# First hand-scheduled version of the whole pre-norm graph layer: node pass, edge matmuls with batch norm, run sums and scatter-add

A Trainium2 kernel in raw Bass, reviewed for correctness before it was run.

## The reference

~~~python
import numpy as np
import jax
import jax.numpy as jnp
def _softmax(x, axis=-1):
    return jax.nn.softmax(x, axis=axis)
def _gelu(x):
    return jax.nn.gelu(x, approximate=True)
def _silu(x):
    return jax.nn.silu(x)
def _sigmoid(x):
    return jax.nn.sigmoid(x)
def _layernorm(x, axis=-1, eps=1e-05):
    m = jnp.mean(x, axis=axis, keepdims=True)
    v = jnp.var(x, axis=axis, keepdims=True)
    return (x - m) / jnp.sqrt(v + eps)
def _scatter_add(tgt, idx, src, axis=0):
    return tgt.at[idx].add(src)
def _segment_sum(src, seg, n):
    return jax.ops.segment_sum(src, seg, n)
kernel_name = 'mk_gnn_preln_d1_gnn_r64_5ff5a5'
def setup_inputs(seed: int=0):
    np.random.seed(seed)
    _w = jnp.asarray
    def _rec_inputs():
        import jax
        import jax.numpy as jnp
        _gk = jax.random.key(seed)
        x = -0.0005121 + 1.001 * jax.random.normal(jax.random.fold_in(_gk, 1), (100000, 64), jnp.float32)
        src = jax.random.randint(jax.random.fold_in(_gk, 2), (25000,), 0, 100000, jnp.int32)
        dst = jax.random.randint(jax.random.fold_in(_gk, 3), (25000,), 0, 100000, jnp.int32)
        _o = jnp.argsort(dst, stable=True)
        src = src[_o]
        dst = dst[_o]
        edge_attr_64 = -9.77346e-05 + 0.999888 * jax.random.normal(jax.random.fold_in(_gk, 11), (25000, 64), jnp.float32)
        return (x, src, dst, edge_attr_64)
    x, src, dst, edge_attr_64 = _rec_inputs()
    def _L0_gnn_setup():
        import jax, jax.numpy as jnp
        import numpy as np
        N_ATOMS = 50000
        N_EDGES = 12500
        NODE_DIM = 64
        EDGE_DIM = 64
        FULL_DIM = 2 * NODE_DIM + EDGE_DIM
        BN_EPS = 1e-05
        def _batchnorm(x, gamma, beta):
            mean = jnp.mean(x, axis=0)
            var = jnp.mean(jnp.square(x - mean), axis=0)
            return (x - mean) * jax.lax.rsqrt(var + BN_EPS) * gamma + beta
        key = jax.random.key(seed)
        ks = jax.random.split(key, 8)
        atom_features = jax.random.normal(ks[0], (N_ATOMS, NODE_DIM), dtype=jnp.float32)
        edge_features = jax.random.normal(ks[1], (N_EDGES, EDGE_DIM), dtype=jnp.float32)
        edge_indices = jax.random.randint(ks[2], (N_EDGES, 2), 0, N_ATOMS, dtype=jnp.int64)
        lim = 1.0 / np.sqrt(FULL_DIM)
        W_filter = jax.random.uniform(ks[3], (NODE_DIM, FULL_DIM), jnp.float32, -lim, lim)
        b_filter = jax.random.uniform(ks[4], (NODE_DIM,), jnp.float32, -lim, lim)
        W_core = jax.random.uniform(ks[5], (NODE_DIM, FULL_DIM), jnp.float32, -lim, lim)
        b_core = jax.random.uniform(ks[6], (NODE_DIM,), jnp.float32, -lim, lim)
        gamma_filter = jnp.ones((NODE_DIM,), jnp.float32)
        beta_filter = jnp.zeros((NODE_DIM,), jnp.float32)
        gamma_core = jnp.ones((NODE_DIM,), jnp.float32)
        beta_core = jnp.zeros((NODE_DIM,), jnp.float32)
        return {'atom_features': atom_features, 'edge_features': edge_features, 'W_filter': W_filter, 'b_filter': b_filter, 'gamma_filter': gamma_filter, 'beta_filter': beta_filter, 'W_core': W_core, 'b_core': b_core, 'gamma_core': gamma_core, 'beta_core': beta_core, 'edge_indices': edge_indices}
    _L0_gnn_all = _L0_gnn_setup()
    _L0_gnn_in = {k: v for k, v in _L0_gnn_all.items() if k in ('W_filter', 'b_filter', 'gamma_filter', 'beta_filter', 'W_core', 'b_core', 'gamma_core', 'beta_core')}
    del _L0_gnn_all
    return {'x': x, 'src': src, 'dst': dst, 'edge_attr_64': edge_attr_64, 'L0_gnn_W_filter': _L0_gnn_in['W_filter'], 'L0_gnn_b_filter': _L0_gnn_in['b_filter'], 'L0_gnn_gamma_filter': _L0_gnn_in['gamma_filter'], 'L0_gnn_beta_filter': _L0_gnn_in['beta_filter'], 'L0_gnn_W_core': _L0_gnn_in['W_core'], 'L0_gnn_b_core': _L0_gnn_in['b_core'], 'L0_gnn_gamma_core': _L0_gnn_in['gamma_core'], 'L0_gnn_beta_core': _L0_gnn_in['beta_core']}
def reference(x, src, dst, edge_attr_64, L0_gnn_W_filter, L0_gnn_b_filter, L0_gnn_gamma_filter, L0_gnn_beta_filter, L0_gnn_W_core, L0_gnn_b_core, L0_gnn_gamma_core, L0_gnn_beta_core):
    import jax
    import jax.numpy as jnp
    def _L0_gnn_ref(atom_features, edge_features, W_filter, b_filter, gamma_filter, beta_filter, W_core, b_core, gamma_core, beta_core, edge_indices):
        import jax, jax.numpy as jnp
        import numpy as np
        N_ATOMS = 50000
        N_EDGES = 12500
        NODE_DIM = 64
        EDGE_DIM = 64
        FULL_DIM = 2 * NODE_DIM + EDGE_DIM
        BN_EPS = 1e-05
        def _batchnorm(x, gamma, beta):
            mean = jnp.mean(x, axis=0)
            var = jnp.mean(jnp.square(x - mean), axis=0)
            return (x - mean) * jax.lax.rsqrt(var + BN_EPS) * gamma + beta
        src = edge_indices[:, 0]
        dst = edge_indices[:, 1]
        z = jnp.concatenate([atom_features[dst], atom_features[src], edge_features], axis=1)
        signal = jax.nn.softplus(_batchnorm(z @ W_core.T + b_core, gamma_core, beta_core))
        gate = jax.nn.sigmoid(_batchnorm(z @ W_filter.T + b_filter, gamma_filter, beta_filter))
        message = gate * signal
        nbr_sumed = jax.ops.segment_sum(message, dst, num_segments=atom_features.shape[0])
        return atom_features + nbr_sumed
    edge_index_t = jnp.stack([src, dst], axis=1)
    h = jnp.maximum(_layernorm(x, axis=-1), 0.0)
    x = x + _L0_gnn_ref(h, edge_attr_64, L0_gnn_W_filter, L0_gnn_b_filter, L0_gnn_gamma_filter, L0_gnn_beta_filter, L0_gnn_W_core, L0_gnn_b_core, L0_gnn_gamma_core, L0_gnn_beta_core, edge_index_t)
    return x
_drawn_inputs = setup_inputs
def setup_inputs(seed=0):
    import zlib
    import numpy as np
    out = dict(_drawn_inputs(seed))
    spreads = {'L0_gnn_gamma_filter': (1.0, 0.6),
     'L0_gnn_beta_filter': (0.0, 0.8),
     'L0_gnn_gamma_core': (1.0, 0.6),
     'L0_gnn_beta_core': (0.0, 0.768)}
    factors = {'L0_gnn_b_filter': 8.0, 'L0_gnn_b_core': 8.0}
    for name, (base, spread) in spreads.items():
        noise = np.random.default_rng([zlib.crc32(name.encode()), seed]).standard_normal(out[name].shape)
        drawn = base * np.exp(spread * noise) if base else spread * noise
        out[name] = jnp.asarray(drawn.astype(out[name].dtype))
    for name, factor in factors.items():
        out[name] = (out[name] * factor).astype(out[name].dtype)
    return out
~~~

## The kernel

A first version; none has passed the check yet.

The kernel computes `x + relu(layernorm(x))` for all nodes and adds gated edge messages at their destination rows. One software-pipelined pass over 49 turns normalises 16 node rows per partition together with the gathered endpoint rows of four edge columns, multiplies by both weight matrices, and keeps the pre-activations in SBUF while batch statistics accumulate. A second pass applies batch norm, sigmoid and softplus, and sums runs of equal destination within a partition, so that each such run is added to DRAM once. The last column is combined across partitions, and a data-dependent branch serves unsorted destinations.

~~~python
from contextlib import ExitStack
import concourse.bass as bass
from concourse import mybir
F32 = mybir.dt.float32
I32 = mybir.dt.int32
ALU = mybir.AluOpType
ACT = mybir.ActivationFunctionType
AX_X = mybir.AxisListType.X
P = 128
RING = 4
BIG = float(1 << 20)
LN_EPS = 1e-5
BN_EPS = 1e-5
class Turn:
    def __init__(self, eng, i, j, shift=0, known=None):
        self.eng, self.i, self.j, self.shift, self.known = eng, i, j, shift, {} if known is None else known
        if isinstance(i, int):
            self.i, self.shift = i + shift, 0
    def back(self, n):
        at = self.j - n
        return Turn(self.eng, self.i, at % RING, self.shift + at // RING, self.known)
    def exists(self):
        return not isinstance(self.i, int) or self.i >= 0
    def is_number(self, k):
        return isinstance(self.i, int) and RING * self.i + self.j == k
    def linear(self, scale, add):
        if isinstance(self.i, int):
            return scale * self.i + add
        if (scale, add) not in self.known:
            self.known[scale, add] = self.eng.snap(self.i * scale + add)
        return self.known[scale, add]
    def count(self, unit):
        return self.linear(unit, unit * (self.shift + 1))
    def count_all(self, unit, short=0):
        return self.linear(unit * RING, unit * (RING * self.shift + self.j + 1) - short)
    def at(self, step):
        return self.linear(step * RING, step * (RING * self.shift + self.j))
def wait_turn(eng, semaphore, turn, unit=1, short=0):
    if turn.exists():
        eng.wait_ge(semaphore, turn.count_all(unit, short))
def wait_slot(eng, semaphores, turn, count):
    if turn.exists():
        eng.wait_ge(semaphores[turn.j], turn.count(16 * count))
def run_turns(eng, turns, body):
    for j in range(RING):
        body(Turn(eng, 0, j))
    with eng.Fori(1, turns // RING) as i:
        known = {}
        for j in range(RING):
            body(Turn(eng, i, j, known=known))
    for k in range(turns // RING * RING, turns):
        body(Turn(eng, k // RING, k % RING))
def gnn_layer(nc, x, src, dst, edge_attr, w_filter, b_filter, g_filter, be_filter,
              w_core, b_core, g_core, be_core, out):
    N, D = x.shape
    E = edge_attr.shape[0]
    G = 4
    C = 2 * D
    EDGE_COLS = -(-E // P)
    TURNS = EDGE_COLS // G
    DUP = P * EDGE_COLS - E
    NODE_ROWS = N // P
    REST = N - P * NODE_ROWS
    R = -(-NODE_ROWS // TURNS)
    R_LAST = NODE_ROWS - R * (TURNS - 1)
    ROWS = R + 2 * G
    assert D == 64 and C == P and EDGE_COLS % G == 0 and TURNS % RING == 1 and DUP < EDGE_COLS
    assert 0 < R_LAST <= R and 0 < REST <= P
    PA = (P - 1) // 16 * 16
    CHUNKS = TURNS + 1
    x_rows = x[0:P * NODE_ROWS, :].rearrange("(p r) d -> p r d", p=P)
    out_rows = out[0:P * NODE_ROWS, :].rearrange("(p r) d -> p r d", p=P)
    edge_rows = edge_attr[0:(P - 1) * EDGE_COLS, :].rearrange("(p t) d -> p t d", p=P - 1)
    edge_last = edge_attr[E - EDGE_COLS:E, :].rearrange("(p t) d -> p t d", p=1)
    ctx = ExitStack()
    with ctx:
        def sb(name, shape, dt=F32):
            return ctx.enter_context(nc.sbuf_tensor(name, shape, dt))
        def sem(name):
            return ctx.enter_context(nc.semaphore(name))
        def sems(name):
            return [sem(f"{name}{j}") for j in range(RING)]
        ident = sb("ident", [P, P])
        lower = sb("lower", [P, P])
        ones = sb("ones", [P, P])
        w_cat = sb("w_cat", [P, 2 * D])
        w_edge = sb("w_edge", [P, D])
        wt_nodes = sb("wt_nodes", [P, C])
        wt_edge = sb("wt_edge", [D, C])
        bias = sb("bias", [P, 1])
        gamma = sb("gamma", [P, 1])
        beta = sb("beta", [P, 1])
        ln_eps = sb("ln_eps", [P, 1])
        idx = sb("idx", [P, 2, EDGE_COLS + RING * G], I32)
        gather_idx = sb("gather_idx", [P, RING, 2, G], I32)
        dst_once = sb("dst_once", [P, EDGE_COLS], I32)
        dst_next = sb("dst_next", [P, EDGE_COLS], I32)
        same = sb("same", [P, EDGE_COLS])
        falls = sb("falls", [P, EDGE_COLS])
        dst_f = sb("dst_f", [P, EDGE_COLS])
        goes_now = sb("goes_now", [P, RING, G])
        run_idx = sb("run_idx", [P, EDGE_COLS], I32)
        goes_on = sb("goes_on", [P, EDGE_COLS])
        nfalls = sb("nfalls", [P, 1])
        is_sorted = sb("is_sorted", [P, 1])
        unsorted = sb("unsorted", [P, 1], I32)
        pre = sb("pre", [P, TURNS * G * P])
        xin = sb("xin", [P, RING, ROWS, D])
        xc = sb("xc", [P, 2, ROWS, D])
        sq = sb("sq", [P, ROWS, D])
        xsum = sb("xsum", [P, 2, ROWS])
        var = sb("var", [P, 2, ROWS])
        std = sb("std", [P, 2, ROWS])
        rstd = sb("rstd", [P, 2, ROWS])
        h = sb("h", [P, 2, ROWS, D])
        y = sb("y", [P, 2, R, D])
        edge = sb("edge", [P, RING, G, D])
        zt = sb("zt", [P, 2, G * P])
        et = sb("et", [D, 2, G * P])
        stats = sb("stats", [P, CHUNKS, 6])
        rest = sb("rest", [P, 6, D])
        rest_c = sb("rest_c", [P, 8])
        moments = sb("moments", [P, 2])
        bn = sb("bn", [P, 6])
        an = zt
        spare = h[:].rearrange("p a r d -> p (a r) d")
        e_gate, c_abs, e_core, log1p = (
            spare[:, n * 2 * G:(n + 1) * 2 * G, :].rearrange("p (b g) d -> p b g d", b=2) for n in range(4))
        den = sb("den", [P, G, D])
        gate = sb("gate", [P, G, D])
        signal = sb("signal", [P, G, D])
        msg = sb("msg", [P, G, D])
        run = sb("run", [P, RING, G, D])
        scatter_idx = sb("scatter_idx", [P, RING, G], I32)
        key = sb("key", [P, 1])
        keys = sb("keys", [P, P])
        equal = sb("equal", [P, P])
        earlier = sb("earlier", [P, P])
        repeats = sb("repeats", [P, 2])
        once_idx = sb("once_idx", [P, 1], I32)
        part = sb("part", [P, D])
        total = sb("total", [P, D])
        def banks(name, shape):
            return [ctx.enter_context(nc.psum_tensor(f"{name}{b}", shape, F32)) for b in range(2)]
        zt_ps = banks("zt_ps", [P, G * P])
        et_ps = banks("et_ps", [P, G * P])
        pre_ps = banks("pre_ps", [P, G * P])
        w_ps = ctx.enter_context(nc.psum_tensor("w_ps", [P, 512], F32))
        k_ps = ctx.enter_context(nc.psum_tensor("k_ps", [P, 512], F32))
        idx_loaded = sem("idx_loaded")
        const_loaded = sem("const_loaded")
        const_made = sem("const_made")
        waited = sem("waited")
        pads_set = sem("pads_set")
        w_turned = sem("w_turned")
        w_ready = sem("w_ready")
        rest_loaded = sem("rest_loaded")
        rest_stored = sem("rest_stored")
        rest_var = sem("rest_var")
        rest_ready = sem("rest_ready")
        rest_std = sem("rest_std")
        link = sem("link")
        bn_ready = sem("bn_ready")
        falls_ready = sem("falls_ready")
        falls_summed = sem("falls_summed")
        runs_ready = sem("runs_ready")
        idx_staged = sem("idx_staged")
        gathered = sems("gathered")
        nodes_loaded = sems("nodes_loaded")
        edges_loaded = sems("edges_loaded")
        summed = sem("summed")
        centred = sem("centred")
        squared = sem("squared")
        var_ready = sem("var_ready")
        std_ready = sem("std_ready")
        rstd_ready = sem("rstd_ready")
        h_ready = sem("h_ready")
        y_ready = sem("y_ready")
        y_stored = sems("y_stored")
        rows_turned = sem("rows_turned")
        zt_copied = sem("zt_copied")
        et_copied = sem("et_copied")
        multiplied = sem("multiplied")
        pre_copied = sem("pre_copied")
        counted = sem("counted")
        bn_var = sem("bn_var")
        bn_std = sem("bn_std")
        affine_done = sem("affine_done")
        act_turned = sem("act_turned")
        gate_exp = sem("gate_exp")
        abs_done = sem("abs_done")
        core_exp = sem("core_exp")
        log_done = sem("log_done")
        one_added = sem("one_added")
        gate_ready = sem("gate_ready")
        signal_ready = sem("signal_ready")
        msg_ready = sem("msg_ready")
        run_step = sem("run_step")
        sidx_staged = sem("sidx_staged")
        goes_staged = sem("goes_staged")
        scattered = sems("scattered")
        run_kept = sem("run_kept")
        def combine_sems(name):
            return {s: sem(f"{name}_{s}") for s in
                    ("key", "keys", "turned", "equal", "earlier", "counted", "flagged", "idx", "part", "summed",
                     "total", "added")}
        tail = combine_sems("tail")
        each = combine_sems("each")
        block = ctx.enter_context(nc.Block())
        @block.sync
        def _(sp):
            sp.wait_ge(pads_set, 3)
            for k, table in enumerate((dst, src)):
                rows = table[0:(P - 1) * EDGE_COLS].rearrange("(p t) -> p t", p=P - 1)
                sp.dma_start(idx[0:PA, k, 0:EDGE_COLS], rows[0:PA, :]).then_inc(idx_loaded, 16)
                sp.dma_start(idx[PA:P - 1, k, 0:EDGE_COLS], rows[PA:P - 1, :]).then_inc(idx_loaded, 16)
                sp.dma_start(idx[P - 1:P, k, 0:EDGE_COLS],
                             table[E - EDGE_COLS:E].rearrange("(p t) -> p t", p=1)).then_inc(idx_loaded, 16)
            def loads(t, rows):
                wait_turn(sp, y_ready, t.back(RING))
                sp.dma_start(xin[:, t.j, 0:rows, :], x_rows[:, bass.ds(t.at(R), rows), :]).then_inc(
                    nodes_loaded[t.j], 16)
                wait_turn(sp, rows_turned, t.back(RING))
                for d, s in ((edge[0:PA], edge_rows[0:PA]), (edge[PA:P - 1], edge_rows[PA:P - 1]),
                             (edge[P - 1:P], edge_last)):
                    sp.dma_start(d[:, t.j, :, :], s[:, bass.ds(t.at(G), G), :]).then_inc(edges_loaded[t.j], 16)
            def store(t, rows):
                wait_turn(sp, y_ready, t)
                sp.dma_start(out_rows[:, bass.ds(t.at(R), rows), :], y[:, t.j % 2, 0:rows, :]).then_inc(
                    y_stored[t.j], 16)
            def turn(t):
                if t.back(RING).exists():
                    store(t.back(RING), R)
                loads(t, R_LAST if t.is_number(TURNS - 1) else R)
                if t.is_number(1):
                    small_loads()
            def small_loads():
                sp.dma_start(rest[0:REST, 0, :], x[P * NODE_ROWS:N, :]).then_inc(rest_loaded, 16)
                for w, at in ((w_filter, 0), (w_core, D)):
                    sp.dma_start(w_cat[at:at + D, :], w[:, 0:2 * D]).then_inc(const_loaded, 16)
                    sp.dma_start(w_edge[at:at + D, :], w[:, 2 * D:3 * D]).then_inc(const_loaded, 16)
                for col, filt, core in ((bias, b_filter, b_core), (gamma, g_filter, g_core),
                                        (beta, be_filter, be_core)):
                    for v, at in ((filt, 0), (core, D)):
                        sp.dma_start(col[at:at + D, :], v.rearrange("(d o) -> d o", o=1)).then_inc(const_loaded, 16)
                rows = dst[0:(P - 1) * EDGE_COLS].rearrange("(p t) -> p t", p=P - 1)
                after = dst[1:(P - 1) * EDGE_COLS + 1].rearrange("(p t) -> p t", p=P - 1)
                for d, s in ((dst_once, rows), (dst_next, after)):
                    sp.dma_start(d[0:PA, :], s[0:PA, :]).then_inc(const_loaded, 16)
                    sp.dma_start(d[PA:P - 1, :], s[PA:P - 1, :]).then_inc(const_loaded, 16)
                sp.dma_start(dst_once[P - 1:P, DUP:EDGE_COLS],
                             dst[E - EDGE_COLS + DUP:E].rearrange("(p t) -> p t", p=1)).then_inc(const_loaded, 16)
                sp.dma_start(dst_next[P - 1:P, 0:EDGE_COLS - 1],
                             dst[E - EDGE_COLS + 1:E].rearrange("(p t) -> p t", p=1)).then_inc(const_loaded, 16)
            run_turns(sp, TURNS, turn)
            end = Turn(sp, TURNS // RING, 0)
            for n in range(RING - 1, 0, -1):
                store(end.back(n), R)
            store(end, R_LAST)
            sp.wait_ge(rest_ready, 1)
            sp.dma_start(out[P * NODE_ROWS:N, :], rest[0:REST, 5, :]).then_inc(rest_stored, 16)
        CONST_LOADED = 16 * (4 + 6 + 6)
        IDX_LOADED = 16 * 6
        @block.gpsimd
        def _(pool):
            nc.gpsimd.memset(idx[:, :, EDGE_COLS:], 0).then_inc(pads_set, 1)
            nc.gpsimd.memset(dst_once[:], int(BIG)).then_inc(pads_set, 1)
            nc.gpsimd.memset(dst_next[:], int(BIG)).then_inc(pads_set, 1)
            nc.gpsimd.memset(ident[:], 0.0).then_inc(const_made, 1)
            nc.gpsimd.memset(ones[:], 1.0).then_inc(const_made, 1)
            nc.gpsimd.memset(ln_eps[:], LN_EPS).then_inc(const_made, 1)
            nc.gpsimd.memset(goes_on[:, 0:1], 0.0).then_inc(const_made, 1)
            nc.gpsimd.memset(run[:, RING - 1, G - 1, :], 0.0).then_inc(const_made, 1)
            pool.wait_ge(const_made, 5)
            nc.gpsimd.affine_select(out=ident[:], in_=ident[:], compare_op=ALU.not_equal, fill=1.0, base=0,
                                    pattern=[[-1, P]], channel_multiplier=1).then_inc(const_made, 1)
            nc.gpsimd.affine_select(out=lower[:], in_=ones[:], compare_op=ALU.is_gt, fill=0.0, base=0,
                                    pattern=[[-1, P]], channel_multiplier=1).then_inc(const_made, 1)
            def gathers(t):
                wait_turn(pool, y_ready, t.back(RING))
                wait_turn(pool, idx_staged, t)
                pool.sem_inc(waited, 1)
                for tile in range(G):
                    for side in range(2):
                        pool.indirect_dma_start(
                            out=xin[:, t.j, R + 2 * tile + side, :], out_offset=None, in_=x,
                            in_offset=bass.IndirectOffsetOnAxis(ap=gather_idx[:, t.j, side, tile:tile + 1], axis=0),
                        ).then_inc(gathered[t.j], 16)
            run_turns(pool, TURNS, gathers)
            end = Turn(pool, TURNS // RING, 0)
            for n in range(RING):
                wait_slot(pool, y_stored, end.back(n), 1)
            pool.wait_ge(rest_stored, 16)
            last_row = pool.snap(pool.to_reg(N - 1))
            def add_rows(values, index):
                return pool.indirect_dma_start(
                    out=out, out_offset=bass.IndirectOffsetOnAxis(ap=index, axis=0), in_=values, in_offset=None,
                    bounds_check=last_row, oob_is_err=False, compute_op=ALU.add)
            def scatter(t):
                wait_turn(pool, sidx_staged, t)
                for tile in range(G):
                    if t.is_number(TURNS - 1) and tile == G - 1:
                        continue
                    wait_turn(pool, run_step, t, G, G - 1 - tile)
                    pool.sem_inc(waited, 1)
                    add_rows(run[:, t.j, tile, :], scatter_idx[:, t.j, tile:tile + 1]).then_inc(scattered[t.j], 16)
            run_turns(pool, TURNS, scatter)
            for n in range(1, RING):
                wait_slot(pool, scattered, end.back(n), G)
            pool.wait_ge(scattered[end.j], end.count(16 * G) - 16)
            with pool.If(pool.value_load(unsorted[0:1, 0:1], min_val=0, max_val=E)):
                with pool.Fori(0, EDGE_COLS - 1) as t:
                    pool.wait_ge(each["total"], pool.snap(t + 1))
                    pool.wait_ge(each["idx"], pool.snap(t + 1))
                    pool.sem_inc(waited, 1)
                    add_rows(total[:], once_idx[:]).then_inc(each["added"], 16)
                    pool.wait_ge(each["added"], pool.snap(16 * t + 16))
            pool.wait_ge(tail["total"], 1)
            pool.wait_ge(tail["idx"], 1)
            add_rows(total[:], once_idx[:]).then_inc(tail["added"], 16)
            pool.wait_ge(tail["added"], 16)
        CONST_MADE = 7
        @block.scalar
        def _(act):
            def stage_idx(t):
                nc.scalar.copy(gather_idx[:, t.j, :, :], idx[:, :, bass.ds(t.at(G), G)]).then_inc(idx_staged, 1)
            act.wait_ge(idx_loaded, IDX_LOADED)
            act.wait_ge(pads_set, 3)
            for j in range(RING):
                stage_idx(Turn(act, 0, j))
            act.wait_ge(w_turned, 1)
            nc.scalar.copy(wt_nodes[:], w_ps[:, 0:C]).then_inc(w_ready, 1)
            nc.scalar.copy(wt_edge[:], w_ps[0:D, C:2 * C]).then_inc(w_ready, 1)
            act.wait_ge(rest_var, 1)
            act.wait_ge(const_made, CONST_MADE)
            nc.scalar.activation(rest_c[0:REST, 3:4], rest_c[0:REST, 2:3], ACT.Sqrt, bias=ln_eps[0:REST, :],
                                 scale=1.0 / D).then_inc(rest_std, 1)
            def products(t):
                if not t.exists():
                    return
                b = t.j % 2
                wait_turn(act, rows_turned, t)
                wait_turn(act, multiplied, t.back(2))
                nc.scalar.copy(zt[:, b, :], zt_ps[b][:]).then_inc(zt_copied, 1)
                nc.scalar.copy(et[:, b, :], et_ps[b][0:D, :]).then_inc(et_copied, 1)
            def keep_pre(t):
                if not t.exists():
                    return
                wait_turn(act, multiplied, t)
                act.wait_ge(const_loaded, CONST_LOADED)
                nc.scalar.activation(pre[:, bass.ds(t.at(G * P), G * P)], pre_ps[t.j % 2][:], ACT.Identity,
                                     bias=bias[:], scale=1.0).then_inc(pre_copied, 1)
            def turn(t):
                b = t.j % 2
                wait_turn(act, var_ready, t.back(1))
                wait_turn(act, centred, t)
                nc.scalar.activation(sq[:], xc[:, b], ACT.Square).then_inc(squared, 1)
                if not t.is_number(TURNS - 1):
                    act.wait_ge(idx_loaded, IDX_LOADED)
                    stage_idx(t.back(-RING))
                products(t.back(1))
                wait_turn(act, var_ready, t)
                nc.scalar.activation(std[:, b, :], var[:, b, :], ACT.Sqrt, bias=ln_eps[:], scale=1.0 / D).then_inc(std_ready, 1)
                keep_pre(t.back(1))
            run_turns(act, TURNS, turn)
            end = Turn(act, TURNS // RING, 0)
            products(end)
            keep_pre(end)
            act.wait_ge(bn_var, 1)
            nc.scalar.activation(bn[:, 0:1], moments[:, 1:2], ACT.Sqrt, bias=ln_eps[:], scale=1.0).then_inc(bn_std, 1)
            def keep_runs(t):
                if not t.exists():
                    return
                wait_turn(act, run_step, t, G)
                act.wait_ge(bn_var, 1)
                nc.scalar.copy(pre[:, bass.ds(t.at(G * P), G * D)],
                               run[:, t.j, :, :].rearrange("p t d -> p (t d)")).then_inc(run_kept, 1)
            def exponentials(t):
                b = t.j % 2
                edges = zt_ps[b][:].rearrange("p (t c) -> p t c", t=G)
                wait_turn(act, act_turned, t)
                wait_turn(act, one_added, t.back(2))
                nc.scalar.activation(e_gate[:, b], edges[:, :, 0:D], ACT.Exp).then_inc(gate_exp, 1)
                nc.scalar.activation(c_abs[:, b], edges[:, :, D:C], ACT.Abs).then_inc(abs_done, 1)
                wait_turn(act, abs_done, t)
                nc.scalar.activation(e_core[:, b], c_abs[:, b], ACT.Exp, scale=-1.0).then_inc(core_exp, 1)
                wait_turn(act, core_exp, t)
                wait_turn(act, signal_ready, t.back(2))
                nc.scalar.activation(log1p[:, b], e_core[:, b], ACT.Ln, bias=ones[:, 0:1], scale=1.0).then_inc(log_done, 1)
                keep_runs(t.back(1))
            run_turns(act, TURNS, exponentials)
            keep_runs(end)
        @block.tensor
        def _(pe):
            def combine(s, n):
                pe.wait_ge(s["keys"], n)
                nc.tensor.transpose(k_ps[:, 0:P], keys[:], ident[:]).then_inc(s["turned"], 1)
                pe.wait_ge(s["equal"], n)
                pe.wait_ge(s["part"], n)
                nc.tensor.matmul(w_ps[:, 0:D], equal[:], part[:], start=True, stop=True).then_inc(s["summed"], 1)
            pe.wait_ge(const_made, CONST_MADE)
            pe.wait_ge(const_loaded, CONST_LOADED)
            nc.tensor.transpose(w_ps[:, 0:C], w_cat[:], ident[:])
            nc.tensor.transpose(w_ps[0:D, C:2 * C], w_edge[:], ident[:]).then_inc(w_turned, 1)
            pe.wait_ge(falls_ready, 1)
            nc.tensor.matmul(k_ps[:, 0:1], ones[:], nfalls[:], start=True, stop=True).then_inc(falls_summed, 1)
            pe.wait_ge(w_ready, 2)
            def turn(t):
                b = t.j % 2
                wait_turn(pe, zt_copied, t.back(2))
                wait_turn(pe, et_copied, t.back(2))
                wait_slot(pe, edges_loaded, t, 3)
                pe.wait_ge(const_made, CONST_MADE)
                for tile in range(G):
                    nc.tensor.transpose(et_ps[b][0:D, tile * P:(tile + 1) * P], edge[:, t.j, tile, :], ident[:])
                wait_turn(pe, h_ready, t)
                pe.wait_ge(const_made, CONST_MADE)
                for tile in range(G):
                    last = nc.tensor.transpose(
                        zt_ps[b][:, tile * P:(tile + 1) * P],
                        h[:, b, R + 2 * tile:R + 2 * tile + 2, :].rearrange("p t d -> p (t d)"), ident[:])
                last.then_inc(rows_turned, 1)
                wait_turn(pe, zt_copied, t)
                wait_turn(pe, pre_copied, t.back(2))
                wait_turn(pe, counted, t.back(2))
                nc.tensor.matmul(pre_ps[b][:], wt_nodes[:], zt[:, b, :], start=True, stop=False)
                wait_turn(pe, et_copied, t)
                pe.wait_ge(const_made, CONST_MADE)
                nc.tensor.matmul(pre_ps[b][:], wt_edge[:], et[:, b, :], start=False, stop=True).then_inc(
                    multiplied, 1)
            run_turns(pe, TURNS, turn)
            def turn_activations(t):
                b = t.j % 2
                wait_turn(pe, signal_ready, t.back(2))
                wait_turn(pe, affine_done, t)
                pe.wait_ge(const_made, CONST_MADE)
                for tile in range(G):
                    at = slice(tile * P, (tile + 1) * P)
                    last = nc.tensor.transpose(zt_ps[b][:, at], an[:, b, at], ident[:])
                last.then_inc(act_turned, 1)
            run_turns(pe, TURNS, turn_activations)
            pe.wait_ge(runs_ready, 1)
            with pe.If(pe.value_load(unsorted[0:1, 0:1], min_val=0, max_val=E)):
                with pe.Fori(0, EDGE_COLS - 1) as t:
                    combine(each, pe.snap(t + 1))
            combine(tail, 1)
        @block.vector
        def _(dve):
            links = [0]
            def linked(instruction):
                links[0] += 1
                instruction.then_inc(link, 1)
                dve.wait_ge(link, links[0])
            V = nc.vector
            def per_row(col):
                return col.unsqueeze(2).to_broadcast([P, ROWS, D])
            dve.wait_ge(const_loaded, CONST_LOADED)
            dve.wait_ge(idx_loaded, IDX_LOADED)
            dve.wait_ge(const_made, CONST_MADE)
            linked(V.tensor_tensor(falls[:], dst_next[:], idx[:, 0, 0:EDGE_COLS], ALU.is_lt))
            V.reduce_sum(nfalls[:], falls[:], axis=AX_X).then_inc(falls_ready, 1)
            linked(V.tensor_tensor(same[:], dst_next[:], dst_once[:], ALU.is_equal))
            linked(V.tensor_copy(dst_f[:], dst_once[:]))
            dve.wait_ge(falls_summed, 1)
            linked(V.tensor_scalar(is_sorted[:], k_ps[:, 0:1], 0.0, None, ALU.is_equal))
            linked(V.tensor_copy(unsorted[:], k_ps[:, 0:1]))
            linked(V.tensor_scalar(goes_on[:, 1:EDGE_COLS], same[:, 0:EDGE_COLS - 1], is_sorted[:], None, ALU.mult))
            linked(V.tensor_scalar(falls[:], same[:], -1.0, 1.0, ALU.mult, ALU.add))
            linked(V.tensor_scalar(same[:], falls[:], is_sorted[:], -BIG, ALU.mult, ALU.mult))
            V.scalar_tensor_tensor(run_idx[:], same[:], BIG, dst_f[:], ALU.add, ALU.add).then_inc(runs_ready, 1)
            r = slice(0, REST)
            dve.wait_ge(rest_loaded, 16)
            linked(V.reduce_sum(rest_c[r, 0:1], rest[r, 0, :], axis=AX_X))
            linked(V.tensor_scalar(rest_c[r, 1:2], rest_c[r, 0:1], 1.0 / D, None, ALU.mult))
            linked(V.tensor_scalar(rest[r, 1, :], rest[r, 0, :], rest_c[r, 1:2], None, ALU.subtract))
            linked(V.tensor_tensor(rest[r, 2, :], rest[r, 1, :], rest[r, 1, :], ALU.mult))
            V.reduce_sum(rest_c[r, 2:3], rest[r, 2, :], axis=AX_X).then_inc(rest_var, 1)
            dve.wait_ge(rest_std, 1)
            linked(V.reciprocal(rest_c[r, 4:5], rest_c[r, 3:4]))
            linked(V.tensor_scalar(rest[r, 3, :], rest[r, 1, :], 0.0, rest_c[r, 4:5], ALU.max, ALU.mult))
            V.tensor_tensor(rest[r, 5, :], rest[r, 3, :], rest[r, 0, :], ALU.add).then_inc(rest_ready, 1)
            def centre(t):
                b = t.j % 2
                wait_slot(dve, gathered, t, 2 * G)
                wait_slot(dve, nodes_loaded, t, 1)
                V.reduce_sum(xsum[:, b, :], xin[:, t.j], axis=AX_X).then_inc(summed, 1)
                wait_turn(dve, summed, t)
                V.scalar_tensor_tensor(xc[:, b], per_row(xsum[:, b, :]), -1.0 / D, xin[:, t.j], ALU.mult,
                                       ALU.add).then_inc(centred, 1)
            def variance(t):
                wait_turn(dve, squared, t)
                V.reduce_sum(var[:, t.j % 2, :], sq[:], axis=AX_X).then_inc(var_ready, 1)
            def normalise(t):
                if not t.exists():
                    return
                b = t.j % 2
                wait_turn(dve, std_ready, t)
                V.reciprocal(rstd[:, b, :], std[:, b, :]).then_inc(rstd_ready, 1)
                wait_turn(dve, rows_turned, t.back(2))
                wait_turn(dve, rstd_ready, t)
                V.scalar_tensor_tensor(h[:, b], xc[:, b], 0.0, per_row(rstd[:, b, :]), ALU.max,
                                       ALU.mult).then_inc(h_ready, 1)
                wait_slot(dve, y_stored, t.back(2), 1)
                wait_turn(dve, h_ready, t)
                V.tensor_tensor(y[:, b], h[:, b, 0:R, :], xin[:, t.j, 0:R, :], ALU.add).then_inc(y_ready, 1)
            def count_stats(t):
                if not t.exists():
                    return
                wait_turn(dve, pre_copied, t)
                dve.wait_ge(const_made, CONST_MADE)
                cols = pre[:, bass.ds(t.at(G * P), G * P)].rearrange("c (t p) -> c t p", t=G)
                V.bn_stats(stats[:, bass.ds(t.at(1), 1), :], cols[:, :, 0:P - 1]).then_inc(counted, 1)
            def turn(t):
                centre(t)
                normalise(t.back(1))
                variance(t)
                count_stats(t.back(2))
            run_turns(dve, TURNS, turn)
            end = Turn(dve, TURNS // RING, 0)
            normalise(end)
            count_stats(end.back(1))
            count_stats(end)
            last_cols = pre[:].rearrange("c (t p) -> c t p", p=P)[:, DUP:EDGE_COLS, P - 1]
            linked(V.bn_stats(stats[:, TURNS, :], last_cols))
            wait_turn(dve, counted, end)
            V.bn_aggr(moments[:], stats[:]).then_inc(bn_var, 1)
            dve.wait_ge(bn_std, 1)
            linked(V.reciprocal(bn[:, 1:2], bn[:, 0:1]))
            scale, shift = bn[:, 2:3], bn[:, 4:5]
            linked(V.tensor_tensor(scale, bn[:, 1:2], gamma[:], ALU.mult))
            linked(V.tensor_tensor(bn[:, 3:4], moments[:, 0:1], scale, ALU.mult))
            linked(V.tensor_tensor(shift, beta[:], bn[:, 3:4], ALU.subtract))
            linked(V.tensor_scalar(bn[0:D, 2:3], bn[0:D, 2:3], -1.0, None, ALU.mult))
            linked(V.tensor_scalar(bn[0:D, 4:5], bn[0:D, 4:5], -1.0, None, ALU.mult))
            def affine(t):
                wait_turn(dve, act_turned, t.back(2))
                dve.wait_ge(const_made, CONST_MADE)
                V.tensor_scalar(an[:, t.j % 2, :], pre[:, bass.ds(t.at(G * P), G * P)], scale, shift, ALU.mult,
                                ALU.add).then_inc(affine_done, 1)
            def messages(t):
                b = t.j % 2
                core = zt_ps[b][:].rearrange("p (t c) -> p t c", t=G)[:, :, D:C]
                wait_turn(dve, gate_exp, t)
                V.tensor_scalar(den[:], e_gate[:, b], 1.0, None, ALU.add).then_inc(one_added, 1)
                wait_turn(dve, one_added, t)
                V.reciprocal(gate[:], den[:]).then_inc(gate_ready, 1)
                wait_turn(dve, log_done, t)
                V.scalar_tensor_tensor(signal[:], core, 0.0, log1p[:, b], ALU.max, ALU.add).then_inc(signal_ready, 1)
                wait_slot(dve, scattered, t.back(RING), G)
                dve.wait_ge(const_made, CONST_MADE)
                V.tensor_copy(scatter_idx[:, t.j, :], run_idx[:, bass.ds(t.at(G), G)]).then_inc(sidx_staged, 1)
                V.tensor_copy(goes_now[:, t.j, :], goes_on[:, bass.ds(t.at(G), G)]).then_inc(goes_staged, 1)
                wait_turn(dve, gate_ready, t)
                wait_turn(dve, signal_ready, t)
                V.tensor_tensor(msg[:], signal[:], gate[:], ALU.mult).then_inc(msg_ready, 1)
                wait_turn(dve, run_kept, t.back(RING))
                wait_turn(dve, goes_staged, t)
                wait_turn(dve, msg_ready, t)
                for tile in range(G):
                    if tile:
                        before = run[:, t.j, tile - 1, :]
                        wait_turn(dve, run_step, t, G, G - tile)
                    else:
                        before = run[:, (t.j - 1) % RING, G - 1, :]
                        wait_turn(dve, run_step, t.back(1), G)
                    V.scalar_tensor_tensor(run[:, t.j, tile, :], before, goes_now[:, t.j, tile:tile + 1],
                                           msg[:, tile, :], ALU.mult, ALU.add).then_inc(run_step, 1)
            def turn2(t):
                if not t.is_number(TURNS - 1):
                    affine(t.back(-1))
                messages(t)
            affine(Turn(dve, 0, 0))
            run_turns(dve, TURNS, turn2)
            def combine(s, n, values, index):
                V.tensor_copy(key[:], index).then_inc(s["key"], 1)
                V.tensor_copy(part[:], values).then_inc(s["part"], 1)
                dve.wait_ge(s["key"], n)
                V.tensor_copy(keys[:], key[:].to_broadcast([P, P])).then_inc(s["keys"], 1)
                dve.wait_ge(s["turned"], n)
                V.tensor_scalar(equal[:], k_ps[:, 0:P], key[:], None, ALU.is_equal).then_inc(s["equal"], 1)
                dve.wait_ge(s["equal"], n)
                V.tensor_tensor(earlier[:], equal[:], lower[:], ALU.mult).then_inc(s["earlier"], 1)
                dve.wait_ge(s["earlier"], n)
                V.reduce_sum(repeats[:, 0:1], earlier[:], axis=AX_X).then_inc(s["counted"], 1)
                dve.wait_ge(s["counted"], n)
                V.tensor_scalar(repeats[:, 1:2], repeats[:, 0:1], 0.0, BIG, ALU.is_gt, ALU.mult).then_inc(
                    s["flagged"], 1)
                dve.wait_ge(s["flagged"], n)
                V.tensor_tensor(once_idx[:], repeats[:, 1:2], key[:], ALU.add).then_inc(s["idx"], 1)
                dve.wait_ge(s["summed"], n)
                V.tensor_copy(total[:], w_ps[:, 0:D]).then_inc(s["total"], 1)
            wait_turn(dve, run_kept, end)
            with dve.If(dve.value_load(unsorted[0:1, 0:1], min_val=0, max_val=E)):
                with dve.Fori(0, EDGE_COLS - 1) as t:
                    n = dve.snap(t + 1)
                    kept = (t // G) * (G * P) + (t % G) * D
                    combine(each, n, pre[:, bass.ds(kept, D)], dst_f[:, bass.ds(t, 1)])
                    dve.wait_ge(each["added"], dve.snap(16 * t + 16))
            combine(tail, 1, run[:, (TURNS - 1) % RING, G - 1, :], dst_f[:, EDGE_COLS - 1:EDGE_COLS])
_INS = ["x", "src", "dst", "edge_attr_64", "L0_gnn_W_filter", "L0_gnn_b_filter", "L0_gnn_gamma_filter",
        "L0_gnn_beta_filter", "L0_gnn_W_core", "L0_gnn_b_core", "L0_gnn_gamma_core", "L0_gnn_beta_core"]
def kernel(**inputs):
    import numpy as np
    import concourse.bacc as bacc
    from concourse.bass_utils import run_bass_kernel_spmd
    nc = bacc.Bacc("TRN2", target_bir_lowering=False, num_devices=1)
    arrays, args = {}, []
    for name in _INS:
        a = np.ascontiguousarray(inputs[name])
        arrays[f"in_{name}"] = a
        args.append(nc.dram_tensor(f"in_{name}", a.shape, mybir.dt.from_np(a.dtype), kind="ExternalInput").ap())
    out = nc.dram_tensor("out", arrays["in_x"].shape, F32, kind="ExternalOutput").ap()
    gnn_layer(nc, *args, out)
    r = run_bass_kernel_spmd(nc, [arrays], core_ids=[0])
    return r.results[0]["out"]
~~~

## The check

The check is the build for the chip, then a run in the instruction-level simulator with its race detector on. The run must end, and the outputs must be finite and agree with the reference within bounds. The ways it can end:

A. it passes
B. a data race: two accesses to the same memory (SBUF, PSUM or DRAM) that nothing orders, a PSUM bank conflict among them
C. a semaphore race: a wait that different increments can meet, or an increment or clear that is not ordered with a wait and can change what the wait sees
D. deadlock or hang: instructions wait on each other for ever, whether the build finds the cycle, the simulator stops, or the run times out
E. NaN or inf turns up in an output or on the way
F. wrong values: finite, but they differ from the reference by more than the check allows
G. a read of memory that was never written or still holds another tile's data, or an access out of bounds
H. the build refuses the kernel: no space, an operand or instruction that the hardware rules do not allow, or a check of the builder such as low-precision accumulation
I. the chip stops the program with an error

## The review, before the run

Sizes: EDGE_COLS 196, TURNS 49, DUP 88, R 16, R_LAST 13, REST 32, ROWS 24. SBUF comes to about 200,750 bytes per partition, of which `pre` is 100,352. The Trainium skill's SBUF page leaves about 208 KiB, so it fits. PSUM uses exactly eight banks. About 92 semaphores are allocated.

**Counts.**
- `CONST_LOADED` is 256: four weight, six vector and six index DMAs. `IDX_LOADED` is 96 for six DMAs. `const_made` reaches 7.
- `run_turns` gives 4 + 44 + 1 = 49 turns.
- `gathered[j]` rises by 128 per use, and the slot is refilled only after `y_ready` of the turn four back.
- `scattered[0]` ends at 13·64 − 16 = 816, matching `end.count(16 * G) - 16`.
- `run_kept` ends at 49.

**Deadlock, first pass.** DVE turn t runs centre(t), normalise(t−1), variance(t), count_stats(t−2). `normalise(t-1)` needs store(t−3), which SP issues in turn t+1; SP gets there with only y_ready(t−3). PE matmul(t) needs counted(t−2) from DVE turn t, which needs pre_copied(t−2) from ACT turn t−1. No cycle. The epilogue `normalise(end)`, `products(end)`, `keep_pre(end)` closes too.

**Reuse in flight.**
- `xin`: both refills wait for `y_ready` four back.
- `gather_idx`: restaged after `centred`, hence after the gather landed.
- `sq`: ACT waits for `var_ready` of the previous turn.
- `h` and `y`: rewritten after `rows_turned` and `y_stored` two back.
- `an = zt`: DVE has seen pre_copied(48), which follows multiplied(48).
- `spare` over `h`: ACT writes after `act_turned`, behind the last transposes and the last `y`.
- `run`: waits on `scattered` and `run_kept` four back.

**PSUM.** `zt_ps`, `et_ps` and `pre_ps` alternate banks with a copy wait two turns back. In pass two DVE reads `core` only after `log_done`, when ACT has left that bank; PE returns after `signal_ready`. Only `pre_ps` accumulates, as start then stop in its own bank.

**Same-engine dependences.** DVE and ACT chains carry their own waits. `run_idx` has no wait of its own on DVE, but later `linked` instructions on that in-order engine are waited for before it is read.

**Indices.** Partition 127 repeats 88 edges. `dst_once` stays BIG there, so `run_idx` is at least 2^20 and the bounds check drops it. Statistics use 49·508 + 108 = 25,000 values, exactly E. Staging past the end reads idx columns up to 207 of 212, which were memset. Turn 48 leaves old finite rows 13 to 15, never stored.

**Scatter to `out`.** The pool waits for every `y_stored` slot and for `rest_stored` first. Destinations are sorted by the input setup, so `unsorted` is 0. A row ends its run outside the last column in at most one partition: a run crossing partitions reaches column 195, which goes to the tail. Accumulating DMAs in flight together therefore touch distinct rows, and the tail waits for all of them. The tail itself merges equal keys with `equal` and drops repeats with `lower`.

**Numerics.** `h` equals max(xc,0)·rstd. The gate half of scale and shift is negated, so 1/(1+exp) is the sigmoid. Softplus is max plus log(1+exp(−|x|)). Batch norm uses population variance and the same 1e-5. Everything is fp32, and indices are exact below 2^24.

**Least trust.** `add_rows` in `scatter` has up to 16 accumulating DMAs in flight on `out`, ordered by data alone. A detector that takes an indirect target as the whole tensor would report a race. Next come `V.bn_stats` with a [128, 4, 127] input against a [128, 1, 6] output, which a strict shape check could refuse, and `t // G`, `t % G` on a loop register in the untaken branch, which must still build.

Chances: A 57, B 15, C 4, D 5, E 2, F 5, G 2, H 9, I 1.

Forecast: A.

## The result

The version passed the check.

## Why

The pass shows that the build accepted the kernel, the run ended, the race detector reported nothing, and the outputs agreed. No earlier try or reduced run is shown, so the reasons below come from the code, and every slip named is not run.

**Scatter-adds into `out`.** Up to 16 accumulating DMAs can be open at once. The Trainium skill's page "DMA: Bandwidth & Descriptors" says that an accumulate reads its destination and writes it later, so overlapping adds can be lost. The data keep them apart:
- With sorted `dst`, a run that crosses partitions ends in column 195 of every partition but its last.
- That column is left out by `if t.is_number(TURNS - 1) and tile == G - 1`. The tail adds it only after `pool.wait_ge(scattered[end.j], end.count(16 * G) - 16)`, which is 816, and the waits on the three other slots.
- Entries inside a run get at least 2^20 and fail the bounds check against `N - 1`.

Scattering column 195 in the loop at its true destination, in place of the tail, could let two partitions name one row in flight. At its `run_idx`, the bounds check would drop the part of a run that crosses into the next partition, because `same` is 1 there.

**Plain stores against adds.** The pool waits for four `y_stored` slots (208, 192, 192, 192) and for `rest_stored` before any scatter. Without these waits, a store could erase a sum.

**Repeated edges in partition 127.** `sp.wait_ge(pads_set, 3)` puts the memset before the loads, and the load of partition 127 starts at column `DUP`, so columns 0 to 87 of `dst_once` keep BIG. Their `run_idx` is -BIG + BIG + BIG, which is dropped. At column 87 `same` is 0, so the run starts afresh at column 88. Statistics take 49·4·127 + 108 = 25,000 values. Counting partition 127 in full would bias the moments.

**First run step.** `before` is `run[:, RING - 1, G - 1, :]`, and it is multiplied by zero from `goes_on[:, 0:1]`. The memset of that slice matters, because the first run step reads it before any step has written it.

**Reuse of `y`.** `wait_slot(dve, y_stored, t.back(2), 1)` holds DVE until the store of the same half has read it. No other wait on DVE covers that completion, so dropping it would give a race.

**Bank `zt_ps[b]` in pass two.** ACT reads it for Exp and Abs, and DVE reads `core` after `wait_turn(dve, log_done, t)`. `log_done` comes after Abs in ACT's chain. Reading `core` straight after `gate_exp` could put DVE in the bank beside ACT's Abs.

**`an = zt`.** `count_stats(end)` makes DVE wait for `pre_copied` of turn 48. That follows the last matmul that reads `zt`.

**What stays open.** Sorted input makes `unsorted` zero, so the `each` loops were built but not run. The pass does not tell whether the detector follows indirect rows one by one. It also does not show how near the outputs came to the bounds.

## On a chip

A simulator pass leaves accuracy and timing on a chip open. The Trainium skill's page "ScalarE: Activation LUTs" gives table errors for exp and a loose budget for sqrt, and no shown run tells whether the simulator models them. The code rests on distinct rows for overlapping accumulates, and no chip run is shown.

## The review in hindsight

The forecast was right. The deciding step was "A row ends its run outside the last column in at most one partition", which turned the riskiest place, 16 open accumulates, into disjoint rows. The counts for `scattered` and the statistics also hold.

Three statements were looser than the code:
- "DVE and ACT chains carry their own waits" does not cover `msg`. The next turn rewrites it before DVE waits for the last `run_step` that reads it. What keeps that write behind the read is DVE's program order, together with the waits on `gate_ready` and `signal_ready` of the later turn, whose instructions stand after the read.
- "SP gets there with only y_ready(t−3)" leaves out that `loads(t)` stands before that store and waits for `y_ready` and `rows_turned` of t−4. Both are already met, so the conclusion stands.
- The index paragraph did not check that the run restarts at column 88 of partition 127. BIG in column 87 settles it.

The worries about the shape of `bn_stats` and about `t // G` were fair to leave open. The pass closes them as far as building goes, and for `bn_stats` as far as running goes.

## What to carry to other kernels

Where accumulating DMAs overlap, prove from the index construction that no two open ones name the same row and that none names a row twice within itself, padded and repeated entries included, and that a semaphore separates any later add that may repeat a row. Before a scatter-add into a buffer that plain stores also fill, check that the full completion count of every store slot is awaited. Where a branch depends on the data, a pass shows the run of only the side the inputs took.
